# A change to a kernel

A Trainium2 kernel in Tile for eight cores. Each change is traced through the code before it is run; then its result is given, and at the end why.

## The inputs

From the reference program:

~~~python
kernel_name = 'mk_adj_resnorm_d1_adj_r2_60206b'
_drawn_inputs = setup_float32
def setup_float32(seed: int=0):
    np.random.seed(seed)
    _w = jnp.asarray
    def _rec_inputs():
        import jax
        import jax.numpy as jnp
        _gk = jax.random.key(0)
        x = 7.22e-05 + 1 * jax.random.normal(jax.random.fold_in(_gk, 1), (128, 128, 256), jnp.float32)
        _a = jax.random.bernoulli(jax.random.fold_in(_gk, 2), 0.125, (128, 128, 128))
        _a = jnp.logical_or(_a, jnp.swapaxes(_a, -1, -2))
        _a = jnp.logical_or(_a, jnp.eye(128, dtype=bool))
        _af = _a.astype(jnp.float32)
        _af = _af * jax.random.uniform(jax.random.fold_in(_gk, 3), (128, 128, 128), jnp.float32, 0.05, 1)
        adj = _af
        return (x, adj)
    x, adj = _rec_inputs()
    def _L0_gnn_setup():
        import jax, jax.numpy as jnp
        import numpy as np
        EPS_LN = 1e-05
        def hypergraph_conv(x, adj, W, b):
            N, C, _ = adj.shape
            H = (adj != 0).astype(x.dtype)
            w = adj.reshape(N, -1)[:, :C]
            xw = jnp.einsum('ncd,hd->nch', x, W)
            Dn = jnp.einsum('nce,ne->nc', H, w)
            Dn = jnp.where(Dn > 0, 1.0 / Dn, 0.0)
            Be = H.sum(axis=1)
            Be = jnp.where(Be > 0, 1.0 / Be, 0.0)
            m = Be[:, :, None] * jnp.einsum('nce,nch->neh', H, xw)
            out = Dn[:, :, None] * jnp.einsum('nce,neh->nch', H, m)
            return out + b
        def layer_norm(x, g, b):
            mu = jnp.mean(x, axis=-1, keepdims=True)
            var = jnp.var(x, axis=-1, keepdims=True)
            return (x - mu) * jax.lax.rsqrt(var + EPS_LN) * g + b
        key = jax.random.key(0)
        ks = jax.random.split(key, 4)
        N, C, Din, Dh, Dout = (16, 512, 256, 512, 256)
        x = jax.random.normal(ks[0], (N, C, Din), dtype=jnp.float32)
        adj = jax.random.uniform(ks[1], (N, C, C), dtype=jnp.float32, minval=0.1, maxval=1.0)
        W1 = jax.random.normal(ks[2], (Dh, Din), dtype=jnp.float32) * (1.0 / np.sqrt(Din))
        b1 = jnp.zeros((Dh,), dtype=jnp.float32)
        gamma = jnp.ones((Dh,), dtype=jnp.float32)
        beta = jnp.zeros((Dh,), dtype=jnp.float32)
        W2 = jax.random.normal(ks[3], (Dout, Dh), dtype=jnp.float32) * (1.0 / np.sqrt(Dh))
        b2 = jnp.zeros((Dout,), dtype=jnp.float32)
        return {'x': x, 'adj': adj, 'W1': W1, 'b1': b1, 'gamma': gamma, 'beta': beta, 'W2': W2, 'b2': b2}
    _L0_gnn_all = _L0_gnn_setup()
    _L0_gnn_in = {k: v for k, v in _L0_gnn_all.items() if k in ('W1', 'b1', 'gamma', 'beta', 'W2', 'b2')}
    del _L0_gnn_all
    return {'x': x, 'adj': adj, 'L0_gnn_W1': _L0_gnn_in['W1'], 'L0_gnn_b1': _L0_gnn_in['b1'], 'L0_gnn_gamma': _L0_gnn_in['gamma'], 'L0_gnn_beta': _L0_gnn_in['beta'], 'L0_gnn_W2': _L0_gnn_in['W2'], 'L0_gnn_b2': _L0_gnn_in['b2']}
def setup_float32(seed=0):
    import zlib
    import numpy as np
    out = dict(_drawn_inputs(seed))
    spreads = {'L0_gnn_b1': (0.0, 0.1),
     'L0_gnn_gamma': (1.0, 0.2),
     'L0_gnn_beta': (0.0, 0.1),
     'L0_gnn_b2': (0.0, 0.545)}
    factors = {}
    for name, (base, spread) in spreads.items():
        noise = np.random.default_rng([zlib.crc32(name.encode()), seed]).standard_normal(out[name].shape)
        drawn = base * np.exp(spread * noise) if base else spread * noise
        out[name] = jnp.asarray(drawn.astype(out[name].dtype))
    for name, factor in factors.items():
        out[name] = (out[name] * factor).astype(out[name].dtype)
    return out
def setup_inputs():
    return {k: jnp.asarray(v).astype(jnp.bfloat16) for k, v in setup_float32(0).items()}
~~~

## The kernel

This version passes the check below.

~~~python
from concourse import bass, mybir
from concourse.libnrt import ArmIdentity, get_dma_mask_from_physical
import contextlib
AF = mybir.ActivationFunctionType
ALU = mybir.AluOpType
BF = mybir.dt.bfloat16
F32 = mybir.dt.float32
ENG = mybir.EngineType
NCORE = 8
NG = 16
C = 128
D = 256
HID = 512
G = 2
NGR = NG // G
EPS = 1e-5
PIECES = [(0, 1), (2, 3), (4, 5), (6,), (7,)]
def input_shard_spec():
    axes = ("core_a", "core_b", "hbm")
    return {"x": (axes, None, None), "adj": (axes, None, None)}
class Op:
    def __init__(self, name, alts, deps, prio, opens=None, frees=None):
        self.name, self.alts, self.deps, self.prio = name, alts, deps, prio
        self.opens, self.frees = opens, frees
        self.start = self.end = self.eng = None
LAT = {"pe": 200, "act": 140, "dve": 130, "pool": 170, "load": 0}
TICK = 3413
class PeClock:
    def __init__(self):
        self.cols = {}
    def rate(self, t):
        k = int(t // TICK)
        if self.cols.get(k - 1, 0) < 3060:
            return 0.833
        return 0.513 if self.cols.get(k - 2, 0) >= 3060 else 0.417
    def run(self, t, shape):
        for n, cols in shape:
            for _ in range(n):
                t += max(cols * self.rate(t), 26)
                k = int(t // TICK)
                self.cols[k] = self.cols.get(k, 0) + cols
        return t
    def dur(self, t, shape):
        r = self.rate(t)
        return sum(n * max(cols * r, 26) for n, cols in shape)
def plan(ops, banks, slack, bias):
    free = {"pe": 0, "act": 0, "dve": 0, "pool": 0}
    slots = {k: [0] * n for k, n in banks.items()}
    held = {}
    clock = PeClock()
    users = {}
    need = {}
    ready = []
    def at(op):
        e0 = next(iter(op.alts))
        return max([d.end + (0 if e0 == "pe" and d.eng == "pe" else LAT[d.eng]) for d in op.deps] or [0])
    for op in ops:
        need[op] = sum(d.end is None for d in op.deps)
        for d in op.deps:
            if d.end is None:
                users.setdefault(d, []).append(op)
        if not need[op]:
            ready.append((op, at(op)))
    order = []
    while ready:
        cand = []
        for op, t0 in ready:
            t = t0
            if op.opens:
                q = slots[op.opens[0]]
                if not q:
                    continue
                t = max(t, min(q))
            best = None
            for e, (dur, _) in op.alts.items():
                s = max(t, free[e])
                f = s + (clock.dur(s, dur) if e == "pe" else dur) + bias.get((op.name, e), 0)
                if best is None or f < best[0]:
                    best = (f, s, e)
            cand.append((best[1], op.prio, best[2], op))
        first = min(c[0] for c in cand)
        t, _, e, op = min((c for c in cand if c[0] <= first + slack), key=lambda c: c[1])
        dur = op.alts[e][0]
        op.eng, op.start = e, t
        op.end = clock.run(t, dur) if e == "pe" else t + dur
        free[e] = op.end
        if op.opens:
            q = slots[op.opens[0]]
            q.remove(min(q))
            held[op.opens[1]] = op.opens[0]
        if op.frees:
            slots[held.pop(op.frees)].append(op.end + LAT[e])
        ready = [c for c in ready if c[0] is not op]
        order.append(op)
        for u in users.get(op, []):
            need[u] -= 1
            if not need[u]:
                ready.append((u, at(u)))
    order.sort(key=lambda o: o.start)
    return order
def kernel(tc, ins, outs):
    nc = tc.nc
    x, adj = ins["x"], ins["adj"]
    W1, b1 = ins["L0_gnn_W1"], ins["L0_gnn_b1"]
    gamma, beta = ins["L0_gnn_gamma"], ins["L0_gnn_beta"]
    W2, b2 = ins["L0_gnn_W2"], ins["L0_gnn_b2"]
    out = outs[0]
    is0 = nc.sync.partition_id() == 0
    with contextlib.ExitStack() as st:
        const = st.enter_context(tc.tile_pool(name="const", bufs=1))
        work = st.enter_context(tc.tile_pool(name="work", bufs=3))
        ps = st.enter_context(tc.tile_pool(name="ps", bufs=1, space=bass.MemoryType.PSUM))
        recv = [const.tile([128, NCORE, G * len(p), D], BF, name=f"recv{k}") for k, p in enumerate(PIECES)]
        osb = [const.tile([128, G * len(p), D], BF, name=f"osb{k}") for k, p in enumerate(PIECES)]
        cc = st.enter_context(tc.collective(
            replica_groups=[list(range(NCORE))],
            shared_outs=[r[:] for r in recv], sems=len(PIECES)))
        adj_sb = const.tile([128, NG, C], BF, name="adj_sb")
        x_sb = const.tile([128, NG, D], BF, name="x_sb")
        wrow = const.tile([NG, C], BF, name="wrow")
        prow = const.tile([12, 128], BF, name="prow")
        W1_sb = const.tile([128, 4, D], BF, name="W1_sb")
        W2_sb = const.tile([128, 2, HID], BF, name="W2_sb")
        b2bc = const.tile([128, D], BF, name="b2bc")
        b2h = const.tile([128, D], BF, name="b2h")
        gbc = const.tile([128, HID], BF, name="gbc")
        def load(a, b):
            nc.sync.dma_start(out=adj_sb[:, a:b, :], in_=adj[a:b].rearrange("n c e -> c n e"))
            nc.sync.dma_start(out=x_sb[:, a:b, :], in_=x[a:b].rearrange("n c e -> c n e"))
        nc.scalar.dma_start(out=wrow[:], in_=adj[:, 0, :])
        nc.scalar.dma_start(out=prow[0:4, :], in_=gamma[:].rearrange("(b p) -> b p", p=128))
        nc.scalar.dma_start(out=prow[4:8, :], in_=beta[:].rearrange("(b p) -> b p", p=128))
        nc.scalar.dma_start(out=prow[8:12, :], in_=b1[:].rearrange("(b p) -> b p", p=128))
        nc.scalar.dma_start(out=gbc[:], in_=gamma[:].unsqueeze(0).to_broadcast([128, HID]))
        nc.scalar.dma_start(out=b2bc[:], in_=b2[:].unsqueeze(0).to_broadcast([128, D]))
        load(0, 2)
        nc.sync.dma_start(out=W1_sb[:], in_=W1.rearrange("(b p) d -> p b d", p=128))
        load(2, 4)
        nc.sync.dma_start(out=W2_sb[:], in_=W2.rearrange("(b p) d -> p b d", p=128))
        load(4, 8)
        load(8, 16)
        ident = const.tile([128, 128], BF, name="ident")
        ident2 = const.tile([128, 128], BF, name="ident2")
        ones = const.tile([128, 128], BF, name="ones")
        twos = const.tile([128, 128], BF, name="twos")
        warmw = const.tile([128, 256], BF, name="warmw")
        epst = const.tile([128, 1], F32, name="epst")
        nc.vector.memset(epst[:], EPS)
        nc.vector.memset(ones[:], 1.0)
        nc.vector.memset(twos[:], 2.0)
        nc.gpsimd.memset(warmw[:], 0.0)
        warm = const.tile([128, 1], F32, name="warm")
        nc.scalar.activation(out=warm[:], in_=epst[:], func=AF.Sqrt)
        nc.gpsimd.affine_select(out=ident[:], in_=ones[:], compare_op=ALU.is_equal, fill=0.0,
                                base=0, pattern=[[-1, 128]], channel_multiplier=1)
        nc.gpsimd.affine_select(out=ident2[:], in_=twos[:], compare_op=ALU.is_equal, fill=0.0,
                                base=0, pattern=[[-1, 128]], channel_multiplier=1)
        BUFS = {"sa": 2, "pu": 2, "pz": 1, "py": 2, "pm": 1}
        pcol = const.tile([128, 12], F32, name="pcol")
        wcol = const.tile([128, NG], BF, name="wcol")
        gcol, becol, b1col = pcol[:, 0:4], pcol[:, 4:8], pcol[:, 8:12]
        W1T = const.tile([128, 2, HID], BF, name="W1T")
        W2T = const.tile([128, 4, D], BF, name="W2T")
        W2n = const.tile([128, 2, HID], BF, name="W2n")
        W2m = const.tile([128, 2, HID], BF, name="W2m")
        wmean = const.tile([128, 2], F32, name="wmean")
        junk = const.tile([128, HID], BF, name="junk")
        W2c = const.tile([128, 4, D], BF, name="W2c")
        brep = const.tile([128, 4, 128], BF, name="brep")
        tbc = const.tile([128, D], F32, name="tbc")
        T = {}
        ops = []
        def bank(tag, key):
            T[key] = ps.tile([128, 512], F32, name=tag, tag=tag, bufs=BUFS[tag])
            return T[key]
        def sb(name, g, shape, dt=BF, bufs=NGR):
            T[name, g] = work.tile(shape, dt, name=name, bufs=bufs)
            return T[name, g]
        def gc(t):
            return t.rearrange("p (a b) -> p a b", a=G)
        def add(name, alts, deps, prio, opens=None, frees=None):
            op = Op(name, alts, deps, prio + OFF.get(name, 0), opens, frees)
            ops.append(op)
            return op
        def mm(n, cols):
            return [(n, cols)]
        nop = (lambda: None)
        def load_at(t):
            op = Op("load", {"load": (0, nop)}, [], -1)
            op.eng, op.start, op.end = "load", t, t
            return op
        def params():
            key = ("pp", 0)
            def e1():
                pp = bank("pm", key)
                nc.tensor.matmul(pp[:, 16:32], lhsT=wrow[:], rhs=ident[0:NG, 0:NG], start=True, stop=True)
                nc.tensor.matmul(pp[:, 0:12], lhsT=prow[:], rhs=ident[0:12, 0:12], start=True, stop=True)
            def e2():
                nc.vector.tensor_copy(out=wcol[:], in_=T[key][:, 16:32])
                nc.vector.tensor_copy(out=pcol[:], in_=T[key][:, 0:12])
                nc.vector.tensor_scalar(out=b2h[:], in0=b2bc[:], scalar1=0.5, scalar2=None, op0=ALU.mult)
            a = add("pp", {"pe": (mm(2, 16), e1)}, [load_at(11500)], -5, opens=("pm", key))
            return add("pcol", {"dve": (300, e2)}, [a], -5, frees=key)
        def weights1():
            key = ("w1", 0)
            def e1():
                p = bank("pu", key)[:].bitcast(BF)
                for db in range(2):
                    for hb in range(4):
                        k = db * 4 + hb
                        nc.tensor.transpose(p[:, k * 128:(k + 1) * 128],
                                            W1_sb[:, hb, db * 128:(db + 1) * 128], ident[:])
            def e2():
                nc.vector.tensor_copy(out=W1T[:].rearrange("p a b -> p (a b)"), in_=T[key][:].bitcast(BF))
            a = add("w1t", {"pe": (mm(8, 128), e1)}, [load_at(W1_AT)], 5, opens=("pu", key))
            return add("W1T", {"dve": (600, e2), "act": (905, lambda: nc.scalar.copy(
                out=W1T[:].rearrange("p a b -> p (a b)"), in_=T[key][:].bitcast(BF)))}, [a], 5, frees=key)
        def weights2(pc):
            k0, k1, k2 = ("w2", 0), ("w2c", 0), ("w2b", 0)
            def eg(ob):
                nc.vector.tensor_tensor(out=W2n[:, ob, :], in0=W2_sb[:, ob, :], in1=gbc[:], op=ALU.mult)
            def em(ob):
                nc.scalar.activation(out=junk[:], in_=W2n[:, ob, :], func=AF.Copy, scale=1.0 / HID,
                                     accum_out=wmean[:, ob:ob + 1])
            def ec(ob):
                nc.vector.tensor_scalar(out=W2m[:, ob, :], in0=W2n[:, ob, :], scalar1=wmean[:, ob:ob + 1], scalar2=None,
                                        op0=ALU.subtract)
            def tr(src, key, tag):
                p = bank(tag, key)[:].bitcast(BF)
                for hb in range(4):
                    for ob in range(2):
                        k = hb * 2 + ob
                        nc.tensor.transpose(p[:, k * 128:(k + 1) * 128],
                                            src[:, ob, hb * 128:(hb + 1) * 128], ident[:])
            def flat(t):
                return t[:].rearrange("p a b -> p (a b)")
            def ebr():
                nc.gpsimd.tensor_tensor(out=brep[:], in0=ones[:].unsqueeze(1).to_broadcast([128, 4, 128]),
                                        in1=becol.unsqueeze(2).to_broadcast([128, 4, 128]), op=ALU.mult)
            def et():
                p = bank("py", k2)
                for hb in range(4):
                    nc.tensor.matmul(p[:, 0:256], lhsT=brep[:, hb, :], rhs=W2T[:, hb, :],
                                     start=hb == 0, stop=hb == 3)
            ld = load_at(W2_AT)
            g0 = add("w2n", {"dve": (333, lambda: eg(0))}, [ld], 6)
            m0 = add("w2mean", {"act": (620, lambda: em(0))}, [g0], 6)
            g1 = add("w2n", {"dve": (333, lambda: eg(1))}, [ld], 6)
            m1 = add("w2mean", {"act": (620, lambda: em(1))}, [g1], 6)
            c0 = add("w2m", {"dve": (260, lambda: ec(0))}, [m0], 6)
            c1 = add("w2m", {"dve": (260, lambda: ec(1))}, [m1], 6)
            tc_ = add("w2ct", {"pe": (mm(8, 128), lambda: tr(W2m, k1, "pz"))}, [c0, c1], 6, opens=("pz", k1))
            w2 = add("W2c", {"dve": (600, lambda: nc.vector.tensor_copy(out=flat(W2c), in_=T[k1][:].bitcast(BF))),
                             "act": (905, lambda: nc.scalar.copy(out=flat(W2c), in_=T[k1][:].bitcast(BF)))},
                     [tc_], 6, frees=k1)
            a = add("w2t", {"pe": (mm(8, 128), lambda: tr(W2_sb, k0, "py"))}, [ld], 7, opens=("py", k0))
            b = add("W2T", {"dve": (600, lambda: nc.vector.tensor_copy(out=flat(W2T), in_=T[k0][:].bitcast(BF))),
                            "act": (905, lambda: nc.scalar.copy(out=flat(W2T), in_=T[k0][:].bitcast(BF)))},
                    [a], 7, frees=k0)
            d = add("brep", {"pool": (1050, ebr)}, [pc], 6)
            e = add("t", {"pe": (mm(4, 256), et)}, [b, d], 7, opens=("py", k2))
            f = add("tbc", {"dve": (331, lambda: nc.vector.tensor_copy(out=tbc[:], in_=T[k2][:, 0:256])),
                            "act": (264, lambda: nc.scalar.copy(out=tbc[:], in_=T[k2][:, 0:256]))}, [e], 7, frees=k2)
            return f, w2
        def fillers(n):
            k = ("fill", 0)
            def ef(i):
                if i == 0:
                    bank("py", k)
                nc.tensor.matmul(T[k][:, 0:256], lhsT=warmw[:, 0:128], rhs=warmw[:], start=True, stop=True)
            prev = None
            for i in range(n):
                f = add("fill", {"pe": (mm(1, 256), lambda i=i: ef(i))}, [prev or load_at(FILL_AT)], 900,
                        opens=("py", k) if i == 0 else None, frees=k if i == n - 1 else None)
                prev = f
        def stage_a(g, pc):
            o = g * G
            s = slice(o, o + G)
            P = PA + g * 10
            k = ("sa", g)
            pk = ("px", g)
            def eH():
                nc.vector.tensor_scalar(out=sb("H", g, [128, G, C])[:], in0=adj_sb[:, s, :], scalar1=0.0, scalar2=None,
                                        op0=ALU.not_equal)
            def eT():
                sa, H = bank("sa", k), T["H", g]
                sah = sa[:, 0:128].bitcast(BF)
                for i in range(G):
                    nc.tensor.transpose(sah[:, i * 128:(i + 1) * 128], H[:, i, :], ident[:])
                for i in range(G):
                    nc.tensor.matmul(sa[:, 128 + i:129 + i], lhsT=H[:, i, :], rhs=ones[:, 0:1], start=True, stop=True)
            def eHT():
                nc.vector.tensor_copy(out=sb("HT", g, [128, G, C])[:], in_=gc(T[k][:, 0:128].bitcast(BF)))
            def eD():
                for i in range(G):
                    nc.tensor.matmul(T[k][:, 128 + G + i:129 + G + i], lhsT=T["HT", g][:, i, :],
                                     rhs=wcol[:, o + i:o + i + 1], start=True, stop=True)
            def eval_():
                nc.vector.tensor_copy(out=sb("val", g, [128, 2 * G], F32)[:], in_=T[k][:, 128:128 + 2 * G])
            def esafe():
                val = T["val", g]
                nc.vector.scalar_tensor_tensor(out=sb("safe", g, [128, 2 * G], F32)[:], in0=val[:], scalar=0.0,
                                               in1=val[:], op0=ALU.is_le, op1=ALU.max)
            def erec():
                nc.vector.reciprocal(out=sb("rec", g, [128, 2 * G], F32)[:], in_=T["safe", g][:])
            def ebd():
                nc.vector.scalar_tensor_tensor(out=sb("bd", g, [128, 2 * G], F32)[:], in0=T["val", g][:], scalar=0.0,
                                               in1=T["rec", g][:], op0=ALU.is_gt, op1=ALU.mult)
            def edg():
                nc.gpsimd.tensor_tensor(out=sb("dg", g, [128, G, C])[:],
                                        in0=ident[:].unsqueeze(1).to_broadcast([128, G, C]),
                                        in1=T["bd", g][:, G:2 * G].unsqueeze(2).to_broadcast([128, G, C]), op=ALU.mult)
            def edgv():
                dg = sb("dg", g, [128, G, C])
                for i in range(G):
                    nc.vector.tensor_scalar(out=dg[:, i, :], in0=ident[:], scalar1=T["bd", g][:, G + i:G + i + 1],
                                            scalar2=None, op0=ALU.mult)
            def epd():
                for i in range(G):
                    nc.tensor.matmul(T[k][:, 256 + i * 128:256 + (i + 1) * 128], lhsT=T["H", g][:, i, :],
                                     rhs=T["dg", g][:, i, :], start=True, stop=True)
            def eHD():
                nc.vector.tensor_tensor(out=sb("HD", g, [128, G, C])[:], in0=gc(T[k][:, 256:512]),
                                        in1=T["bd", g][:, 0:G].unsqueeze(2).to_broadcast([128, G, C]), op=ALU.mult)
            def eHDa():
                HD = sb("HD", g, [128, G, C])
                for i in range(G):
                    nc.scalar.activation(out=HD[:, i, :], in_=T[k][:, 256 + i * 128:256 + (i + 1) * 128], func=AF.Copy,
                                         scale=T["bd", g][:, i:i + 1])
            def epg():
                for i in range(G):
                    nc.tensor.matmul(T[k][:, i * 128:(i + 1) * 128], lhsT=T["HT", g][:, i, :],
                                     rhs=T["HD", g][:, i, :], start=True, stop=True)
            def eAT():
                nc.scalar.copy(out=sb("AT", g, [128, G, C])[:], in_=gc(T[k][:, 0:256]))
            def eATv():
                nc.vector.tensor_copy(out=sb("AT", g, [128, G, C])[:], in_=gc(T[k][:, 0:256]))
            def epx():
                px = bank("pu", pk)
                for db in range(2):
                    for i in range(G):
                        q = db * G + i
                        nc.tensor.matmul(px[:, q * 128:(q + 1) * 128], lhsT=x_sb[:, o + i, db * 128:(db + 1) * 128],
                                         rhs=T["AT", g][:, i, :], start=True, stop=True)
            def eAX():
                nc.scalar.copy(out=sb("AX", g, [128, 2, G * C])[:], in_=T[pk][:].rearrange("p (a b) -> p a b", a=2))
            def eAXv():
                nc.vector.tensor_copy(out=sb("AX", g, [128, 2, G * C])[:], in_=T[pk][:].rearrange("p (a b) -> p a b", a=2))
            H = add("H", {"dve": (135, eH)}, [load_at(ADJ_AT[g])], P)
            t = add("T", {"pe": (mm(G, 128) + mm(G, 1), eT)}, [H], P, opens=("sa", k))
            HT = add("HT", {"dve": (198, eHT)}, [t], P)
            Dm = add("D", {"pe": (mm(G, 1), eD)}, [HT, pc], P)
            v = add("val", {"dve": (70, eval_)}, [Dm], P)
            sf = add("safe", {"dve": (75, esafe)}, [v], P)
            rc = add("rec", {"dve": (95, erec)}, [sf], P)
            bd = add("bd", {"dve": (75, ebd)}, [rc], P)
            dg = add("dg", DGALT(edg, edgv), [bd], P)
            pd = add("pd", {"pe": (mm(G, 128), epd)}, [dg], P)
            HD = add("HD", {"dve": (335, eHD), "act": (500, eHDa)}, [pd], P)
            pg = add("pg", {"pe": (mm(G, 128), epg)}, [HD], P)
            AT = add("AT", {"act": (264, eAT), "dve": (332, eATv)}, [pg], P, frees=k)
            px = add("px", {"pe": (mm(2 * G, 128), epx)}, [AT, load_at(X_AT[g])], P, opens=("pu", pk))
            AX = add("AX", {"act": (478, eAX), "dve": (598, eAXv)}, [px], P, frees=pk)
            return AT, AX
        def stage_b(g, AX, w1):
            P = PB + g * 10
            Rs, Ss = [], []
            for h2 in range(2):
                k = ("pu", g, h2)
                def eu(k=k, h2=h2):
                    pu = bank("pu", k)
                    for j in range(2):
                        hb = h2 * 2 + j
                        for db in range(2):
                            nc.tensor.matmul(pu[:, j * 256:(j + 1) * 256], lhsT=W1T[:, db, hb * 128:(hb + 1) * 128],
                                             rhs=T["AX", g][:, db, :], start=db == 0, stop=db == 1)
                def eR(j, k=k, h2=h2):
                    hb = h2 * 2 + j
                    if hb == 0:
                        sb("R", g, [128, 4, G * C])
                        sb("S", g, [128, 4, G * C])
                    nc.scalar.activation(out=T["R", g][:, hb, :], in_=T[k][:, j * 256:(j + 1) * 256], func=AF.Relu,
                                         bias=b1col[:, hb:hb + 1])
                def eS(eng, h2=h2):
                    R, S = T["R", g], T["S", g]
                    q = slice(h2 * 2, h2 * 2 + 2)
                    eng.tensor_tensor(out=S[:, q, :], in0=R[:, q, :], in1=R[:, q, :], op=ALU.mult)
                u = add("u", {"pe": (mm(4, 256), eu)}, [AX, w1], P, opens=("pu", k))
                r0 = add("R", {"act": (358, lambda f=eR: f(0))}, [u] + Rs[:1], P)
                r1 = add("R", {"act": (358, lambda f=eR: f(1))}, [u, r0], P, frees=k)
                sq = add("S", SALT(lambda f=eS: f(nc.gpsimd), lambda f=eS: f(nc.vector)), [r0, r1], P)
                Rs += [r0, r1]
                Ss.append(sq)
            return Rs, Ss
        def stage_c(g, AT, Rs, Ss, tb, w2):
            o = g * G
            P = PC + g * 10
            piece = next(i for i, p in enumerate(PIECES) if g in p)
            ob = (g - PIECES[piece][0]) * G
            km, kz, ky = ("pm", g), ("pz", g), ("py", g)
            def epm():
                pm, R, S = bank("pm", km), T["R", g], T["S", g]
                for src, c0 in ((R, 0), (S, G)):
                    for i in range(G):
                        for hb in range(4):
                            nc.tensor.matmul(pm[:, c0 + i:c0 + i + 1], lhsT=src[:, hb, i * C:(i + 1) * C],
                                             rhs=ones[:, 0:1], start=hb == 0, stop=hb == 3)
            def em1():
                nc.vector.tensor_copy(out=sb("m1", g, [128, G], F32)[:], in_=T[km][:, 0:G])
            def emsq():
                nc.vector.tensor_tensor(out=sb("msq", g, [128, G], F32)[:], in0=T["m1", g][:], in1=T["m1", g][:],
                                        op=ALU.mult)
            def ee2():
                nc.vector.scalar_tensor_tensor(out=sb("e2", g, [128, G], F32)[:], in0=T[km][:, G:2 * G],
                                               scalar=float(HID), in1=T["msq", g][:], op0=ALU.mult, op1=ALU.max)
            def evar():
                nc.vector.tensor_tensor(out=sb("var", g, [128, G], F32)[:], in0=T["e2", g][:], in1=T["msq", g][:],
                                        op=ALU.subtract)
            def esd():
                nc.scalar.activation(out=sb("sd", g, [128, G], F32)[:], in_=T["var", g][:], func=AF.Sqrt,
                                     bias=epst[:], scale=1.0 / (HID * HID))
            def ers():
                nc.vector.reciprocal(out=sb("rs", g, [128, G], F32)[:], in_=T["sd", g][:])
            def ez(i):
                if i == 0:
                    bank("pz", kz)
                for hb in range(4):
                    nc.tensor.matmul(T[kz][:, i * 256:(i + 1) * 256], lhsT=T["R", g][:, hb, i * C:(i + 1) * C],
                                     rhs=W2c[:, hb, :], start=hb == 0, stop=hb == 3)
            def eZ(i):
                if i == 0:
                    sb("Z", g, [128, G, D])
                nc.vector.scalar_tensor_tensor(out=T["Z", g][:, i, :], in0=T[kz][:, i * 256:(i + 1) * 256],
                                               scalar=T["rs", g][:, i:i + 1], in1=tbc[:], op0=ALU.mult, op1=ALU.add)
            def exb(eng):
                eng.tensor_tensor(out=sb("xb", g, [128, G, D])[:], in0=x_sb[:, o:o + G, :],
                                  in1=b2h[:].unsqueeze(1).to_broadcast([128, G, D]), op=ALU.add)
            def epre():
                py = bank("py", ky)
                nc.tensor.matmul(py[:], lhsT=ident2[:], rhs=T["xb", g][:], start=True, stop=False)
            def ey(i):
                nc.tensor.matmul(T[ky][:, i * 256:(i + 1) * 256], lhsT=T["AT", g][:, i, :], rhs=T["Z", g][:, i, :],
                                 start=False, stop=i == G - 1)
            def ebn(i):
                if i == 0:
                    sb("st6", g, [128, G, 6], F32)
                    sb("mv", g, [128, G, 2], F32)
                nc.vector.bn_stats(out=T["st6", g][:, i, :], in_=T[ky][:, i * 256:(i + 1) * 256])
            def eba():
                for i in range(G):
                    nc.vector.bn_aggr(out=T["mv", g][:, i, :], in_=T["st6", g][:, i, :])
            def esd2():
                nc.scalar.activation(out=sb("sd2", g, [128, G], F32)[:], in_=T["mv", g][:, :, 1], func=AF.Sqrt,
                                     bias=epst[:])
            def ers2():
                nc.vector.reciprocal(out=sb("rs2", g, [128, G], F32)[:], in_=T["sd2", g][:])
            def enm():
                nc.vector.scalar_tensor_tensor(out=sb("nm", g, [128, G], F32)[:], in0=T["mv", g][:, :, 0], scalar=-1.0,
                                               in1=T["rs2", g][:], op0=ALU.mult, op1=ALU.mult)
            def eO(i):
                nc.scalar.activation(out=osb[piece][:, ob + i, :], in_=T[ky][:, i * 256:(i + 1) * 256],
                                     func=AF.Identity, bias=T["nm", g][:, i:i + 1], scale=T["rs2", g][:, i:i + 1])
            def eOv(i):
                nc.vector.tensor_scalar(out=osb[piece][:, ob + i, :], in0=T[ky][:, i * 256:(i + 1) * 256],
                                        scalar1=T["rs2", g][:, i:i + 1], scalar2=T["nm", g][:, i:i + 1],
                                        op0=ALU.mult, op1=ALU.add)
            pm = add("pm", {"pe": (mm(8 * G, 1), epm)}, Rs + Ss, P, opens=("pm", km))
            m1 = add("m1", {"dve": (70, em1)}, [pm], P)
            ms = add("msq", {"dve": (70, emsq)}, [m1], P)
            e2 = add("e2", {"dve": (70, ee2)}, [ms], P, frees=km)
            va = add("var", {"dve": (70, evar)}, [e2], P)
            sd = add("sd", {"act": (190, esd)}, [va], P)
            rs = add("rs", {"dve": (80, ers)}, [sd], P)
            z0 = add("z", {"pe": (mm(4, 256), lambda: ez(0))}, Rs + [w2], P, opens=("pz", kz))
            z1 = add("z", {"pe": (mm(4, 256), lambda: ez(1))}, [z0], P)
            Z0 = add("Z", {"dve": (396, lambda: eZ(0))}, [z1, rs, tb], P)
            Z1 = add("Z", {"dve": (396, lambda: eZ(1))}, [z1, rs, tb, Z0], P, frees=kz)
            xb = add("xb", {"dve": (340, lambda: exb(nc.vector)), "pool": (1107, lambda: exb(nc.gpsimd))},
                     [load_at(X_AT[g]), pc], P)
            pr = add("pre", {"pe": (mm(1, 512), epre)}, [z1, xb], P, opens=("py", ky))
            y0 = add("y", {"pe": (mm(1, 256), lambda: ey(0))}, [pr, Z0, AT], P)
            y1 = add("y", {"pe": (mm(1, 256), lambda: ey(1))}, [y0, Z1], P)
            b0 = add("bn", {"dve": (335, lambda: ebn(0))}, [y1], P)
            b1 = add("bn", {"dve": (335, lambda: ebn(1))}, [y1, b0], P)
            ba = add("ba", {"dve": (230, eba)}, [b0, b1], P)
            s2 = add("sd2", {"act": (190, esd2)}, [ba], P)
            r2 = add("rs2", {"dve": (80, ers2)}, [s2], P)
            nm = add("nm", {"dve": (75, enm)}, [r2], P)
            oo = {"act": (451, lambda: eO(0)), "dve": (460, lambda: eOv(0))}
            o2 = {"act": (451, lambda: eO(1)), "dve": (460, lambda: eOv(1))}
            if g < NGR - 1:
                del oo["dve"], o2["dve"]
            O0 = add("O", oo, [nm], P)
            O1 = add("O", o2, [nm, O0] if g < NGR - 1 else [nm], P, frees=ky)
            if g == PIECES[piece][-1]:
                add("send", {"pool": (2000, lambda: send(piece))}, [O0, O1], PS + g * 10)
        outr = out.rearrange("(r n) c d -> c r n d", r=NCORE)
        def send(k):
            o, n, O = PIECES[k][0] * G, G * len(PIECES[k]), osb[k]
            for arm in tc.SwitchCoreId([ENG.Pool], n=256):
                rank = int(arm.logical) % 8
                if rank == 0:
                    cc.wait_entry_barrier(synchronizes=[recv[k][:]])
                    cc.wait_inc(cc.sems[k], sum(nmask(arm, r) for r in range(1, 8)), acquire=[recv[k][:]])
                else:
                    dst = target(arm)
                    cc.remote_dma(recv[k][:, rank], O[:], remote_sem=cc.sems[k], pid=dst.pa.pnc,
                                  routing_id=arm.pa.rid,
                                  dma_engine_mask=get_dma_mask_from_physical(arm.pa.phys, dst.pa.phys))
            nc.sync.dma_start(out=outr[:, 0, o:o + n, :], in_=O[:], cond=is0)
            for r in range(1, NCORE):
                nc.sync.dma_start(out=outr[:, r, o:o + n, :], in_=recv[k][:, r], cond=is0)
        PA, PB, PC, PS = 20, 10, 0, 0
        OFF = {}
        BIAS = {("S", "pool"): -600}
        SLACK = 60
        NFILL, FILL_AT = 12, 10260
        W1_AT, W2_AT = 13200, 15300
        ADJ_AT = [11400, 13300, 16000, 16000, 17500, 17500, 17500, 17500]
        X_AT = [12400, 14200, 16700, 16700, 18500, 18500, 18500, 18500]
        def SALT(p, v):
            return {"pool": (1107, p), "dve": (340, v)}
        def DGALT(p, v):
            return {"pool": (569, p), "dve": (326, v)}
        pc = params()
        fillers(NFILL)
        w1 = weights1()
        tb, w2 = weights2(pc)
        for g in range(NGR):
            AT, AX = stage_a(g, pc)
            Rs, Ss = stage_b(g, AX, w1)
            stage_c(g, AT, Rs, Ss, tb, w2)
        order = plan(ops, BUFS, SLACK, BIAS)
        with tc.manual_schedule(engines={ENG.PE, ENG.Activation, ENG.DVE, ENG.Pool}):
            for op in order:
                op.alts[op.eng][1]()
_PHYS = {}
def _arm_of(node, logical):
    if not _PHYS:
        for k in range(256):
            a = ArmIdentity(k, n=256)
            _PHYS[(k // 128, int(a.logical) % 128)] = a
    return _PHYS[(node, logical % 128)]
def target(arm, r=0):
    lg = int(arm.logical)
    return _arm_of(int(arm) // 128, lg - lg % 8 + r)
def nmask(arm, r):
    src, dst = target(arm, r), target(arm, 0)
    return bin(get_dma_mask_from_physical(src.pa.phys, dst.pa.phys)).count("1")
~~~

## The check

Each version is built for the chip and then run in the instruction-level simulator with its race detector on. The run must end, and the outputs must be finite and agree with the reference within bounds. A version can fail by a data race, a semaphore race, a deadlock, NaN or inf, wrong values, a read of memory that it has not written, or a refusal by the build. The simulator fills memory that was never written with NaN and refuses most reads of bytes that still belong to an earlier tile. Tile gives a tile its slot at its first write; tiles of one tag take their slots in the order in which the code first writes them, while other ready work may be reordered; a deadlock over slots is found when the kernel is built. The race detector takes semaphore waits and drains, with what follows from them, as order. Queue order serves between TensorE's matmuls and transposes, except in the row-tile case below; on another engine it does not order a compute instruction's write after an earlier compute instruction's read, whatever the distance. It also counts as data races, when nothing orders them, two engines on one PSUM bank and 32-partition quadrant, reads included; two matmuls from different row tiles of one tiling mode into one bank and quadrant; and two Pool instructions in which different Q7 cores both read or both write the same 16 partitions, the cores being counted from each operand's start partition. A wait on an engine's compute instruction covers its earlier compute instructions. Most reads of SBUF or PSUM bytes last written under another tensor's name are refused, padding included.

## Change 1, to the kernel above

~~~diff
--- before.py
+++ after.py
@@ -14,7 +14,7 @@
 G = 2
 NGR = NG // G
 EPS = 1e-5
-PIECES = [(0, 1), (2, 3), (4, 5), (6,), (7,)]
+PIECES = [(g,) for g in range(NGR)]
 def input_shard_spec():
     axes = ("core_a", "core_b", "hbm")
     return {"x": (axes, None, None), "adj": (axes, None, None)}
@@ -23,6 +23,7 @@
         self.name, self.alts, self.deps, self.prio = name, alts, deps, prio
         self.opens, self.frees = opens, frees
         self.start = self.end = self.eng = None
+        self.pre = 0
 LAT = {"pe": 200, "act": 140, "dve": 130, "pool": 170, "load": 0}
 TICK = 3413
 class PeClock:
@@ -73,7 +74,7 @@
                 t = max(t, min(q))
             best = None
             for e, (dur, _) in op.alts.items():
-                s = max(t, free[e])
+                s = max(t, free[e] + op.pre)
                 f = s + (clock.dur(s, dur) if e == "pe" else dur) + bias.get((op.name, e), 0)
                 if best is None or f < best[0]:
                     best = (f, s, e)
@@ -118,47 +119,50 @@
         adj_sb = const.tile([128, NG, C], BF, name="adj_sb")
         x_sb = const.tile([128, NG, D], BF, name="x_sb")
         wrow = const.tile([NG, C], BF, name="wrow")
-        prow = const.tile([12, 128], BF, name="prow")
+        prow = const.tile([8, 128], BF, name="prow")
         W1_sb = const.tile([128, 4, D], BF, name="W1_sb")
         W2_sb = const.tile([128, 2, HID], BF, name="W2_sb")
         b2bc = const.tile([128, D], BF, name="b2bc")
         b2h = const.tile([128, D], BF, name="b2h")
         gbc = const.tile([128, HID], BF, name="gbc")
-        def load(a, b):
-            nc.sync.dma_start(out=adj_sb[:, a:b, :], in_=adj[a:b].rearrange("n c e -> c n e"))
-            nc.sync.dma_start(out=x_sb[:, a:b, :], in_=x[a:b].rearrange("n c e -> c n e"))
-        nc.scalar.dma_start(out=wrow[:], in_=adj[:, 0, :])
-        nc.scalar.dma_start(out=prow[0:4, :], in_=gamma[:].rearrange("(b p) -> b p", p=128))
-        nc.scalar.dma_start(out=prow[4:8, :], in_=beta[:].rearrange("(b p) -> b p", p=128))
-        nc.scalar.dma_start(out=prow[8:12, :], in_=b1[:].rearrange("(b p) -> b p", p=128))
-        nc.scalar.dma_start(out=gbc[:], in_=gamma[:].unsqueeze(0).to_broadcast([128, HID]))
-        nc.scalar.dma_start(out=b2bc[:], in_=b2[:].unsqueeze(0).to_broadcast([128, D]))
-        load(0, 2)
-        nc.sync.dma_start(out=W1_sb[:], in_=W1.rearrange("(b p) d -> p b d", p=128))
-        load(2, 4)
-        nc.sync.dma_start(out=W2_sb[:], in_=W2.rearrange("(b p) d -> p b d", p=128))
-        load(4, 8)
-        load(8, 16)
+        load_a = lambda a, b: nc.sync.dma_start(out=adj_sb[:, a:b, :], in_=adj[a:b].rearrange("n c e -> c n e"))
+        load_x = lambda a, b: nc.sync.dma_start(out=x_sb[:, a:b, :], in_=x[a:b].rearrange("n c e -> c n e"))
+        epst = const.tile([128, 1], F32, name="epst")
+        nc.vector.memset(epst[:], EPS)
+        warm = const.tile([128, 1], F32, name="warm")
+        with tc.manual_schedule(engines={ENG.Activation, ENG.SP}):
+            nc.scalar.activation(out=warm[:], in_=epst[:], func=AF.Sqrt)
+            nc.scalar.dma_start(out=prow[4:8, :], in_=b1[:].rearrange("(b p) -> b p", p=128))
+            nc.scalar.dma_start(out=prow[0:4, :], in_=beta[:].rearrange("(b p) -> b p", p=128))
+            nc.scalar.dma_start(out=gbc[:], in_=gamma[:].unsqueeze(0).to_broadcast([128, HID]))
+            nc.scalar.dma_start(out=b2bc[:], in_=b2[:].unsqueeze(0).to_broadcast([128, D]))
+            load_a(0, 2)
+            nc.sync.dma_start(out=wrow[:], in_=adj[:, 0, :])
+            load_x(0, 2)
+            nc.sync.dma_start(out=W1_sb[:], in_=W1.rearrange("(b p) d -> p b d", p=128))
+            load_a(2, 4)
+            nc.sync.dma_start(out=W2_sb[:], in_=W2.rearrange("(b p) d -> p b d", p=128))
+            load_x(2, 4)
+            load_a(4, 8)
+            load_x(4, 8)
+            load_a(8, 16)
+            load_x(8, 16)
         ident = const.tile([128, 128], BF, name="ident")
         ident2 = const.tile([128, 128], BF, name="ident2")
         ones = const.tile([128, 128], BF, name="ones")
         twos = const.tile([128, 128], BF, name="twos")
         warmw = const.tile([128, 256], BF, name="warmw")
-        epst = const.tile([128, 1], F32, name="epst")
-        nc.vector.memset(epst[:], EPS)
         nc.vector.memset(ones[:], 1.0)
         nc.vector.memset(twos[:], 2.0)
-        nc.gpsimd.memset(warmw[:], 0.0)
-        warm = const.tile([128, 1], F32, name="warm")
-        nc.scalar.activation(out=warm[:], in_=epst[:], func=AF.Sqrt)
+        nc.vector.memset(warmw[:], 0.0)
         nc.gpsimd.affine_select(out=ident[:], in_=ones[:], compare_op=ALU.is_equal, fill=0.0,
                                 base=0, pattern=[[-1, 128]], channel_multiplier=1)
         nc.gpsimd.affine_select(out=ident2[:], in_=twos[:], compare_op=ALU.is_equal, fill=0.0,
                                 base=0, pattern=[[-1, 128]], channel_multiplier=1)
         BUFS = {"sa": 2, "pu": 2, "pz": 1, "py": 2, "pm": 1}
-        pcol = const.tile([128, 12], F32, name="pcol")
+        pcol = const.tile([128, 8], F32, name="pcol")
         wcol = const.tile([128, NG], BF, name="wcol")
-        gcol, becol, b1col = pcol[:, 0:4], pcol[:, 4:8], pcol[:, 8:12]
+        becol, b1col = pcol[:, 0:4], pcol[:, 4:8]
         W1T = const.tile([128, 2, HID], BF, name="W1T")
         W2T = const.tile([128, 4, D], BF, name="W2T")
         W2n = const.tile([128, 2, HID], BF, name="W2n")
@@ -190,17 +194,21 @@
             op.eng, op.start, op.end = "load", t, t
             return op
         def params():
-            key = ("pp", 0)
+            kw, kp = ("pw", 0), ("pp", 0)
             def e1():
-                pp = bank("pm", key)
-                nc.tensor.matmul(pp[:, 16:32], lhsT=wrow[:], rhs=ident[0:NG, 0:NG], start=True, stop=True)
-                nc.tensor.matmul(pp[:, 0:12], lhsT=prow[:], rhs=ident[0:12, 0:12], start=True, stop=True)
+                nc.tensor.matmul(bank("pm", kw)[:, 0:16], lhsT=wrow[:], rhs=ident[0:NG, 0:NG], start=True, stop=True)
             def e2():
-                nc.vector.tensor_copy(out=wcol[:], in_=T[key][:, 16:32])
-                nc.vector.tensor_copy(out=pcol[:], in_=T[key][:, 0:12])
-                nc.vector.tensor_scalar(out=b2h[:], in0=b2bc[:], scalar1=0.5, scalar2=None, op0=ALU.mult)
-            a = add("pp", {"pe": (mm(2, 16), e1)}, [load_at(11500)], -5, opens=("pm", key))
-            return add("pcol", {"dve": (300, e2)}, [a], -5, frees=key)
+                nc.tensor.matmul(bank("pm", kp)[:, 0:8], lhsT=prow[:], rhs=ident[0:8, 0:8], start=True, stop=True)
+            w = add("pw", {"pe": (mm(1, 16), e1)}, [load_at(W_AT)], -5, opens=("pm", kw))
+            wc = add("wcol", {"dve": (80, lambda: nc.vector.tensor_copy(out=wcol[:], in_=T[kw][:, 0:16]))}, [w], -5,
+                     frees=kw)
+            p = add("pp", {"pe": (mm(1, 16), e2)}, [load_at(P_AT)], -5, opens=("pm", kp))
+            pc = add("pcol", {"dve": (80, lambda: nc.vector.tensor_copy(out=pcol[:], in_=T[kp][:, 0:8]))}, [p], -5,
+                     frees=kp)
+            bh = add("b2h", {"dve": (135, lambda: nc.vector.tensor_scalar(out=b2h[:], in0=b2bc[:], scalar1=0.5,
+                                                                          scalar2=None, op0=ALU.mult))},
+                     [load_at(B2_AT)], 5)
+            return wc, pc, bh
         def weights1():
             key = ("w1", 0)
             def e1():
@@ -243,9 +251,10 @@
                     nc.tensor.matmul(p[:, 0:256], lhsT=brep[:, hb, :], rhs=W2T[:, hb, :],
                                      start=hb == 0, stop=hb == 3)
             ld = load_at(W2_AT)
-            g0 = add("w2n", {"dve": (333, lambda: eg(0))}, [ld], 6)
+            lg = load_at(G_AT)
+            g0 = add("w2n", {"dve": (333, lambda: eg(0))}, [ld, lg], 6)
             m0 = add("w2mean", {"act": (620, lambda: em(0))}, [g0], 6)
-            g1 = add("w2n", {"dve": (333, lambda: eg(1))}, [ld], 6)
+            g1 = add("w2n", {"dve": (333, lambda: eg(1))}, [ld, lg], 6)
             m1 = add("w2mean", {"act": (620, lambda: em(1))}, [g1], 6)
             c0 = add("w2m", {"dve": (260, lambda: ec(0))}, [m0], 6)
             c1 = add("w2m", {"dve": (260, lambda: ec(1))}, [m1], 6)
@@ -362,7 +371,7 @@
             px = add("px", {"pe": (mm(2 * G, 128), epx)}, [AT, load_at(X_AT[g])], P, opens=("pu", pk))
             AX = add("AX", {"act": (478, eAX), "dve": (598, eAXv)}, [px], P, frees=pk)
             return AT, AX
-        def stage_b(g, AX, w1):
+        def stage_b(g, AX, w1, pc):
             P = PB + g * 10
             Rs, Ss = [], []
             for h2 in range(2):
@@ -386,7 +395,7 @@
                     q = slice(h2 * 2, h2 * 2 + 2)
                     eng.tensor_tensor(out=S[:, q, :], in0=R[:, q, :], in1=R[:, q, :], op=ALU.mult)
                 u = add("u", {"pe": (mm(4, 256), eu)}, [AX, w1], P, opens=("pu", k))
-                r0 = add("R", {"act": (358, lambda f=eR: f(0))}, [u] + Rs[:1], P)
+                r0 = add("R", {"act": (358, lambda f=eR: f(0))}, [u, pc] + Rs[:1], P)
                 r1 = add("R", {"act": (358, lambda f=eR: f(1))}, [u, r0], P, frees=k)
                 sq = add("S", SALT(lambda f=eS: f(nc.gpsimd), lambda f=eS: f(nc.vector)), [r0, r1], P)
                 Rs += [r0, r1]
@@ -476,7 +485,7 @@
             Z0 = add("Z", {"dve": (396, lambda: eZ(0))}, [z1, rs, tb], P)
             Z1 = add("Z", {"dve": (396, lambda: eZ(1))}, [z1, rs, tb, Z0], P, frees=kz)
             xb = add("xb", {"dve": (340, lambda: exb(nc.vector)), "pool": (1107, lambda: exb(nc.gpsimd))},
-                     [load_at(X_AT[g]), pc], P)
+                     [load_at(X_AT[g]), bh], P)
             pr = add("pre", {"pe": (mm(1, 512), epre)}, [z1, xb], P, opens=("py", ky))
             y0 = add("y", {"pe": (mm(1, 256), lambda: ey(0))}, [pr, Z0, AT], P)
             y1 = add("y", {"pe": (mm(1, 256), lambda: ey(1))}, [y0, Z1], P)
@@ -493,7 +502,7 @@
             O0 = add("O", oo, [nm], P)
             O1 = add("O", o2, [nm, O0] if g < NGR - 1 else [nm], P, frees=ky)
             if g == PIECES[piece][-1]:
-                add("send", {"pool": (2000, lambda: send(piece))}, [O0, O1], PS + g * 10)
+                add("send", {"pool": (450, lambda: send(piece))}, [O0, O1], PS + g * 10).pre = 1500
         outr = out.rearrange("(r n) c d -> c r n d", r=NCORE)
         def send(k):
             o, n, O = PIECES[k][0] * G, G * len(PIECES[k]), osb[k]
@@ -508,27 +517,27 @@
                                   routing_id=arm.pa.rid,
                                   dma_engine_mask=get_dma_mask_from_physical(arm.pa.phys, dst.pa.phys))
             nc.sync.dma_start(out=outr[:, 0, o:o + n, :], in_=O[:], cond=is0)
-            for r in range(1, NCORE):
-                nc.sync.dma_start(out=outr[:, r, o:o + n, :], in_=recv[k][:, r], cond=is0)
+            for j in range(n):
+                nc.sync.dma_start(out=outr[:, 1:NCORE, o + j, :], in_=recv[k][:, 1:NCORE, j], cond=is0)
         PA, PB, PC, PS = 20, 10, 0, 0
         OFF = {}
         BIAS = {("S", "pool"): -600}
         SLACK = 60
         NFILL, FILL_AT = 12, 10260
-        W1_AT, W2_AT = 13200, 15300
+        W1_AT, W2_AT, W_AT, P_AT, G_AT, B2_AT = 13200, 15300, 11600, 12800, 14500, 15000
         ADJ_AT = [11400, 13300, 16000, 16000, 17500, 17500, 17500, 17500]
         X_AT = [12400, 14200, 16700, 16700, 18500, 18500, 18500, 18500]
         def SALT(p, v):
             return {"pool": (1107, p), "dve": (340, v)}
         def DGALT(p, v):
             return {"pool": (569, p), "dve": (326, v)}
-        pc = params()
+        wc, pc, bh = params()
         fillers(NFILL)
         w1 = weights1()
         tb, w2 = weights2(pc)
         for g in range(NGR):
-            AT, AX = stage_a(g, pc)
-            Rs, Ss = stage_b(g, AX, w1)
+            AT, AX = stage_a(g, wc)
+            Rs, Ss = stage_b(g, AX, w1, pc)
             stage_c(g, AT, Rs, Ss, tb, w2)
         order = plan(ops, BUFS, SLACK, BIAS)
         with tc.manual_schedule(engines={ENG.PE, ENG.Activation, ENG.DVE, ENG.Pool}):
~~~

### Trace

1. The diff in order, without judgement.
- `PIECES` becomes eight one-group pieces. `recv0..7` are `[128, 8, 2, 256]`, `osb0..7` are `[128, 2, 256]`, and there are 8 collective semaphores.
- `Op.pre` enters the planner as `free[e] + op.pre`.
- `prow` shrinks to `[8, 128]`: beta in rows 0:4, b1 in rows 4:8, no gamma.
- The loads move into a manual schedule on Activation and SP; `wrow` moves to the SP queue and `epst`/`warm` move up.
- `warmw` is set by the Vector engine.
- `pcol` becomes `[128, 8]` with `becol` 0:4 and `b1col` 4:8.
- `params` becomes `pw`/`wcol`, `pp`/`pcol` and `b2h`, with two generations of tag `pm`.
- `w2n` gains `lg`; `stage_b` gains `pc`; `xb` depends on `bh`; `send` gets 450 plus a `pre` of 1500.
- Root output goes by graph `j` over ranks 1:8. Load-time constants are added, and `stage_a` gets `wc`.

2. Pieces. In `stage_c`, `piece = next(i for i, p in enumerate(PIECES) if g in p)` gives piece = g, and `ob = (g - g) * 2 = 0`. For g=0, `o=0, n=2`; for g=4, `o=8`; for g=7, `o=14`, covering 14 and 15 of 16. `g == PIECES[piece][-1]` holds for every g, so there are eight sends. The `recv` bytes per partition stay 8·16·256·2 = 65536 in total, and `osb` stays at 8192. Space does not grow.

3. Semaphores. Does any wait see increments of two pieces? Sender `rank` uses `remote_sem=cc.sems[k]` once per piece, and the root waits `sum(nmask(arm, r) for r in range(1, 8))` on the same `cc.sems[k]`. With `sems=len(PIECES)` = 8, each semaphore serves one piece and one wait, and the count comes from the same masks as the sends. Each wait names `acquire=[recv[k][:]]`, and each barrier call names its own `recv[k]`. No counter is shared.

4. Output DMA. For k=4, j=1: `outr[:, 1:NCORE, o + j, :]` is `[128, 7, 256]` at graph 9 of ranks 1 to 7; `recv[k][:, 1:NCORE, j]` is also `[128, 7, 256]`. Partitions are dim 0 on the SBUF side, and the last dim is a contiguous 512 bytes. Rank 0 comes from `O[:]` at `outr[:, 0, o:o+n, :]`. Over j=0,1 and k=0..7 each row is written once. The sources `recv[k][:, 1:8]` are exactly the slots `recv[k][:, rank]` filled by senders 1 to 7; slot 0 is never read. The data is ordered by the root's acquire. Nothing overlaps.

5. Parameters. `pp` computes `prow.T @ ident[0:8, 0:8]`, K=8, output `[128, 8]`: columns 0:4 are beta, 4:8 are b1, as `becol` and `b1col` slice them. Is gamma still needed in column form? `gcol` has no user in the printed code; gamma enters through `gbc`. `wcol` reads 16 columns written by `pw` with K=16, N=16. Both write a region they fully cover. Values are unchanged.

6. First write before first read in emission. `wcol` is read by `eD`, which now depends on `wc` through the `stage_a` argument. `b1col` is read by `eR`: `r0` lists `[u, pc]`, and `r1` lists `r0`. `becol` is read by `ebr`, dep `pc`. `b2h` is read by `exb`, dep `bh`; `bh` is a local of `kernel`, assigned before `stage_c` runs, so the closure resolves. `b2h` reads `b2bc`, loaded earlier in the text. `xb` no longer depends on `pc`, but touches neither `pcol` nor `wcol`. Each reader therefore follows its writer, and Tile then adds the semaphores whatever the guessed load times are.

7. Slots of `pm`, one buffer. `pw` opens ("pw",0) and `wcol` frees it; `pp` opens ("pp",0) and `pcol` frees it. `plan` gives `pp` a start no earlier than the end of `wcol` plus 130, so after the sort by start `wcol` stands before `pp`. The later `pm` of each group needs `Rs`, hence `pc`, hence `pp` is done. Each free needs only its own matmul, so the chain cannot close on itself.

8. Does the new dependence of `r0` on `pc` make a cycle over `pu`? `u` holds a `pu` slot until `r1`, which needs `pcol`. `pcol` needs `pm` only, and no earlier `pm` holder needs `pu`. No cycle.

9. Could later parameters let `pre` take both `py` slots before `t`? `t` needs `brep`, which needs `pc`. `pre` needs `z1`, which holds the single `pz`; `Z1` frees that after `tb`. So only g=0 can hold `py` before `tbc` exists. The other slot is with the fillers or `w2t`, both of which end without `tbc`. `t` then opens. Closed.

10. `pre` on `send`. `s = max(t, free[e] + op.pre)` only delays its start; `at` still gives t at or after the ends of `O0` and `O1`. The sort by start keeps dependencies first. Pool's `free` stays monotone. Only the model and the plan that it yields change.

11. Early manual schedule. `epst` is memset on the Vector engine before `nc.scalar.activation` reads it; that is a cross-engine dependence that Tile synchronises. DMAs on the Activation and SP queues write distinct tiles, distinct rows (`prow[4:8]`, `prow[0:4]`) or distinct slices `a:b` of `adj_sb` and `x_sb`, so completion order between them does not matter. They wait on nothing computed later. The Trainium skill's DMA page makes the full completion count the only proof of landing; these loads are ordinary Tile accesses, so their readers get that wait.

12. `warmw` memset on VectorE is legal for an SBUF bf16 tile; the fillers read it as written. `W_AT` through `B2_AT` are assigned before `params()` is called, and `load_at(G_AT)` likewise. The copies `T[kw][:, 0:16]` and `T[kp][:, 0:8]` are PSUM reads on VectorE with one PSUM input.

13. PSUM stays 2+2+1+2+1 = 8 banks. `pw` and `pp` are single-matmul groups starting at SBUF partition 0, so the same row position is used and their generations are separated by the `wcol` read.

14. Weighing: no fault follows from the printed lines. The riskiest new access is the per-graph root read of `recv[k][:, 1:NCORE, j]`, closed by `cc.wait_inc(cc.sems[k], ..., acquire=[recv[k][:]])` with one semaphore per piece. What remains open is whether the builder accepts eight collective semaphores and SP in a manual schedule, which no printed line denies. The forecast is a pass.

Verdict before the run: it passes the check (chance of passing: 84 in 100).

### Result

The version passed the check.

## Why change 1 passed

A near version read memory that it had not written, or went out of bounds:

~~~text
concourse.bass_interp.WorkerFailure: Worker process crashed during simulation: 1 (exit code 1), 2 (exit code 1), 3 (exit code 1), 5 (exit code 1), 6 (exit code 1), 7 (exit code 1), 8 (exit code 1)
Worker 1 raised RuntimeError: Attempt to read data for sbuf tensor prow_127 (id: 25) accessed memory that's partially uninitialized
(The other workers' errors are in this exception's `raised`, and on stderr.)
~~~

From that version to this one:

~~~diff
--- before.py
+++ after.py
@@ -120,5 +120,5 @@
         x_sb = const.tile([128, NG, D], BF, name="x_sb")
         wrow = const.tile([NG, C], BF, name="wrow")
-        prow = const.tile([12, 128], BF, name="prow")
+        prow = const.tile([8, 128], BF, name="prow")
         W1_sb = const.tile([128, 4, D], BF, name="W1_sb")
         W2_sb = const.tile([128, 2, HID], BF, name="W2_sb")
@@ -133,6 +133,6 @@
         with tc.manual_schedule(engines={ENG.Activation, ENG.SP}):
             nc.scalar.activation(out=warm[:], in_=epst[:], func=AF.Sqrt)
-            nc.scalar.dma_start(out=prow[8:12, :], in_=b1[:].rearrange("(b p) -> b p", p=128))
-            nc.scalar.dma_start(out=prow[4:8, :], in_=beta[:].rearrange("(b p) -> b p", p=128))
+            nc.scalar.dma_start(out=prow[4:8, :], in_=b1[:].rearrange("(b p) -> b p", p=128))
+            nc.scalar.dma_start(out=prow[0:4, :], in_=beta[:].rearrange("(b p) -> b p", p=128))
             nc.scalar.dma_start(out=gbc[:], in_=gamma[:].unsqueeze(0).to_broadcast([128, HID]))
             nc.scalar.dma_start(out=b2bc[:], in_=b2[:].unsqueeze(0).to_broadcast([128, D]))
@@ -161,7 +161,7 @@
                                 base=0, pattern=[[-1, 128]], channel_multiplier=1)
         BUFS = {"sa": 2, "pu": 2, "pz": 1, "py": 2, "pm": 1}
-        pcol = const.tile([128, 12], F32, name="pcol")
+        pcol = const.tile([128, 8], F32, name="pcol")
         wcol = const.tile([128, NG], BF, name="wcol")
-        becol, b1col = pcol[:, 4:8], pcol[:, 8:12]
+        becol, b1col = pcol[:, 0:4], pcol[:, 4:8]
         W1T = const.tile([128, 2, HID], BF, name="W1T")
         W2T = const.tile([128, 4, D], BF, name="W2T")
@@ -199,10 +199,10 @@
                 nc.tensor.matmul(bank("pm", kw)[:, 0:16], lhsT=wrow[:], rhs=ident[0:NG, 0:NG], start=True, stop=True)
             def e2():
-                nc.tensor.matmul(bank("pm", kp)[:, 0:12], lhsT=prow[:], rhs=ident[0:12, 0:12], start=True, stop=True)
+                nc.tensor.matmul(bank("pm", kp)[:, 0:8], lhsT=prow[:], rhs=ident[0:8, 0:8], start=True, stop=True)
             w = add("pw", {"pe": (mm(1, 16), e1)}, [load_at(W_AT)], -5, opens=("pm", kw))
             wc = add("wcol", {"dve": (80, lambda: nc.vector.tensor_copy(out=wcol[:], in_=T[kw][:, 0:16]))}, [w], -5,
                      frees=kw)
             p = add("pp", {"pe": (mm(1, 16), e2)}, [load_at(P_AT)], -5, opens=("pm", kp))
-            pc = add("pcol", {"dve": (80, lambda: nc.vector.tensor_copy(out=pcol[:], in_=T[kp][:, 0:12]))}, [p], -5,
+            pc = add("pcol", {"dve": (80, lambda: nc.vector.tensor_copy(out=pcol[:], in_=T[kp][:, 0:8]))}, [p], -5,
                      frees=kp)
             bh = add("b2h", {"dve": (135, lambda: nc.vector.tensor_scalar(out=b2h[:], in0=b2bc[:], scalar1=0.5,
~~~

The easiest place to break was the `prow` tile once the gamma load was dropped. `pp` contracts over all of it: `lhsT=prow[:], rhs=ident[0:8, 0:8]`. Every partition of `prow` is therefore read, so every row needs a writer.

Here `prow = const.tile([8, 128], BF, name="prow")` has eight rows. `prow[4:8, :]` receives b1 and `prow[0:4, :]` receives beta, so rows 0 to 7 are all written. `becol, b1col = pcol[:, 0:4], pcol[:, 4:8]` follows the same order, so the values reach their readers.

The near version kept `prow` at `[12, 128]`, loaded b1 into `prow[8:12, :]` and beta into `prow[4:8, :]`, and still multiplied `prow[:]` by `ident[0:12, 0:12]`. Rows 0 to 3 had no writer. Its message names exactly that tensor: "sbuf tensor prow_127 ... accessed memory that's partially uninitialized". That `becol` and `b1col` skipped the gamma columns did not help, because the matmul reads the rows anyway. The deciding rule is the check's: a plain matmul's read of memory that was never written is refused. The message applies it.

The new root reads hold too. `cc.wait_inc` only declares the count, and this core's later reads of the buffer in `acquire=[recv[k][:]]` wait for it. The per-graph reads of `recv[k][:, 1:NCORE, j]` come after it.

On a chip. No chip run of this version is shown, and a pass in the simulator leaves that open.

The trace in hindsight. The forecast was right. Step 5 decided it with the K=8 contraction and the column map, and step 1 lists rows 0:4 and 4:8 as loaded. Step 5 says of `pw` and `pp` that "Both write a region they fully cover", but does not state that the rows read equal the rows written; step 11 names the two row ranges only for DMA order. Step 14 ranked the `recv` read as riskiest, while the near version failed at `prow`.



Step 3's counts rest on `nmask`, whose mask function is not printed. The result settles the doubt left in step 14: the builder accepts eight collective semaphores and SP in a manual schedule.

To carry over. When a change removes one of several loads that fill a packed tile, check that every partition which a later whole-tile matmul reads still has a writer, even if the matching output columns are unused, and that the column slices moved with the rows.
